# A change to a kernel

A Trainium2 kernel in raw Bass. Each change is traced through the code before it is run; then its result is given, and at the end why.

## The inputs

From the reference program:

~~~python
kernel_name = 'mk_flamingo_gated_d2_seqx_r4_644b22'
~~~

The reference program's inputs, by name, type and shape:

~~~text
x: float32 [8, 256, 256]
ctx_1024: float32 [8, 77, 256]
g_xattn: float32 [2]
g_ffn: float32 [2]
L0_xattn_Wq: float32 [256, 256]
L0_xattn_Wkv: float32 [512, 256]
L0_xattn_Wout: float32 [256, 256]
L0_xattn_bout: float32 [256]
L0_ffn_w1: float32 [8, 256, 704]
L0_ffn_w3: float32 [8, 256, 704]
L0_ffn_w2: float32 [8, 704, 256]
L1_xattn_W_q: float32 [256, 256]
L1_xattn_b_q: float32 [256]
L1_xattn_W_k: float32 [256, 256]
L1_xattn_b_k: float32 [256]
L1_xattn_W_v: float32 [256, 256]
L1_xattn_b_v: float32 [256]
L1_xattn_W_o: float32 [256, 256]
L1_xattn_b_o: float32 [256]
L1_ffn_ln_g: float32 [256]
L1_ffn_ln_b: float32 [256]
L1_ffn_Wr: float32 [256, 7]
L1_ffn_W1: float32 [7, 256, 1024]
L1_ffn_W3: float32 [7, 256, 1024]
L1_ffn_W2: float32 [7, 1024, 256]
L1_ffn_W1s: float32 [256, 1024]
L1_ffn_W3s: float32 [256, 1024]
L1_ffn_W2s: float32 [1024, 256]
~~~

## The kernel

This version passes the check below. Parts that the changes do not touch are left out, as marked.

~~~python
from contextlib import ExitStack
import numpy as np
import concourse.bass as bass
from concourse import mybir
ALU = mybir.AluOpType
ACT = mybir.ActivationFunctionType
F32 = mybir.dt.float32
F32R = mybir.dt.float32r
I32 = mybir.dt.int32
AX_X = mybir.AxisListType.X
P = 128
B, S, D = 8, 256, 256
KT = D // P
HALVES = S // P
T = B * HALVES
KV, H, HD = 77, 16, 16
HT = H // KT
SC = KV * HT
PT = -(-SC // P)
KP = PT * P // HT
E0, F0 = 8, 704
C0 = S // E0
M0 = 6
E1, F1, CAP = 7, 1024, 732
FT = F1 // P
SLOTS = E1 * CAP
TT, TR = 6, CAP // 6
HC = CAP // 2
EPS = 1e-5
PIECE = 512
Q, K, V, O = range(4)
def flamingo_program(nc, x, ctx_t, attn_w, rows, cols, gates, router_w, w_first, w_second, xe, ye, v_d, out):
    with ExitStack() as scope:
        def sem(name):
            return scope.enter_context(nc.semaphore(name))
        def psum(name, shape):
            return scope.enter_context(nc.psum_tensor(name, shape, F32))
        place = [nc.sbuf_base + (-nc.sbuf_base) % 64]
        def sb(name, shape, dt=F32):
            size = int(np.prod(shape[1:])) * 4
            t = nc.alloc_sbuf_tensor_at(name, shape, dt, offset=place[0])
            place[0] += size + (-size) % 64
            return t
        xs = sb("residual", [P, T, D])
        act_hi = sb("act_hi", [P, KT, B * S], F32R)
        act_lo = sb("act_lo", [P, KT, B * S], F32R)
        raw = sb("raw", [P, 9, PIECE])
        w_hi = sb("w_hi", [P, 12, PIECE], F32R)
        w_lo = sb("w_lo", [P, 12, PIECE], F32R)
        yh = sb("yh", [P, B, HALVES * D])
        ident = sb("ident", [P, P])
        before = sb("before", [P, P])
        ones = sb("ones", [P, P])
        head_mask = sb("head_mask", [P, HT])
        neg_half = sb("neg_half", [P, HALVES])
        eps_tile = sb("eps", [P, HALVES])
        row = sb("row", [P, 4, D])
        bias_cols = sb("bias_cols", [P, 2, 3, KT])
        gate = sb("gate", [P, 4])
        tanh_gate = sb("tanh_gate", [P, 4])
        rw = sb("rw", [P, KT, 8])
        logits = sb("logits", [P, T, 8])
        warm = sb("warm", [P, 1])
# ... lines 64 to 86 stand in the diff
        xn2 = sb("xn2", [P, HALVES, D])
        stage = sb("stage", [P, KT, S])
        o_t = sb("o_t", [P, KT, S])
        ctx_b = sb("ctx_b", [P, KT, KV])
        waited = sb("waited", [P, 1])
        stats = sb("stats", [P, HALVES, 6])
        mv = sb("mv", [P, HALVES, 2])
        rstd = sb("rstd", [P, HALVES])
        mx = sb("mx", [P, 4, HT])
        total = sb("total", [P, 4, HT])
        recip = sb("recip", [P, 4, HT])
        stats2 = sb("stats2", [P, HALVES, 6])
        mv2 = sb("mv2", [P, HALVES, 2])
        rstd2 = sb("rstd2", [P, HALVES])
        stats3 = sb("stats3", [P, HALVES, 6])
        mv3 = sb("mv3", [P, HALVES, 2])
        rstd3 = sb("rstd3", [P, HALVES])
        wa = sb("wa", [P, KT, 4, D])
        end_late = place[0]
        place[0] = late
        xe_hi = sb("xe_hi", [P, KT, CAP], F32R)
        xe_lo = sb("xe_lo", [P, KT, CAP], F32R)
# ... lines 109 to 124 left out
        end_ffn = place[0]
# ... lines 126 to 128 left out
        assert max(end_late, end_ffn) <= nc.sbuf_usable_end, (end_late, end_ffn, nc.sbuf_usable_end)
        def yg(k, t):
            if k == 1:
                return yh_rows[:, t * D:(t + 1) * D]
            n = B * S // 2 // D
# ... lines 134 to 137 left out
        bank_p = [psum(f"bank_p{i}", [P, 512]) for i in range(2)]
        banks = [bank[0][:], bank[1][:], score[0][:, 0:512], score[0][:, 512:], score[1][:, 0:512], score[1][:, 512:],
                 bank_p[0][:], bank_p[1][:]]
# ... lines 141 to 145 left out
        consts, masked, zeros, v_zero, tanh_done = sem("consts"), sem("masked"), sem("zeros"), sem("v_zero"), sem("tanh_done")
        bias_done = sem("bias_done")
        stats_done, mv_done, eps_done, rstd_done, xn_ready, xnt_psum, xnt_ready = (
            sem(n) for n in ("stats_done", "mv_done", "eps_done", "rstd_done", "xn_ready", "xnt_psum", "xnt_ready"))
# ... lines 150 to 155 left out
        k_psum, kt_ready, kb_ready, q_psum, qt_ready = (sem(n) for n in ("k_psum", "kt_ready", "kb_ready", "q_psum", "qt_ready"))
# ... lines 157 to 160 left out
        x_ffn, xb_done = sem("x_ffn"), sem("xb_done")
        hi13, lo13, hi2, lo2, lo2_first = sem("hi13"), sem("lo13"), sem("hi2"), sem("lo2"), sem("lo2_first")
        gu_psum, silu_done, gu_free, hid_hi_done, hid_ready, tail_zero = (
            sem(n) for n in ("gu_psum", "silu_done", "gu_free", "hid_hi_done", "hid_ready", "tail_zero"))
        y0_psum, y0_done, y0_first = sem("y0_psum"), sem("y0_done"), sem("y0_first")
# ... lines 166 to 177 left out
        PIECES0 = M0 * E0
        SHARED_CHUNKS = B * S // PIECE
        EARLY = SHARED_CHUNKS // 2
        GU_SHARED = M0 * E0
# ... lines 182 to 184 left out
        assert SLOTS * D % (P * B) == 0 and SLOTS * D // P // B <= B * HALVES * D
        def mm3(o, a_hi, a_lo, b_hi, b_lo, start, stop):
            nc.tensor.matmul(o, a_hi, b_hi, start=start, stop=False)
            nc.tensor.matmul(o, a_hi, b_lo, start=False, stop=False)
            return nc.tensor.matmul(o, a_lo, b_hi, start=False, stop=stop)
        def piece13_slot_load(x1, f):
            return E0 + (2 * x1 if f < 4 else x1) + 1
        def piece2_slot_load(x1, j):
            return E0 + 2 * x1 + 2
# ... lines 194 to 199 left out
        def _(sp):
            def matrix(layer, w):
                return sp.dma_start(wa[:, :, w, :], attn_w[layer, :, :, w, :].rearrange("k p n -> p k n"))
            def place_values(b, g):
                sp.wait_ge(v_ready, g + 1)
                v_g = v_d[bass.ds(g, 1), :, :].rearrange("a k n -> (a k) n")
                sp.dma_start(v_g[0:KV, :], v_rows[0:KV, bass.ds(b % 2, 1), :].rearrange("p a d -> p (a d)")).then_inc(v_out, 16)
                sp.wait_ge(v_out, 16 * g + 16)
                for dt in range(KT):
                    if not isinstance(g, int) or g > 0:
                        sp.wait_ge(pv_psum, KT * g - KT + 1 + dt)
                    for h in range(HT):
                        at = (dt * HT + h) * HD
                        sp.dma_start(v_blk[h:P:HT, dt * PT:(dt + 1) * PT, h * HD:(h + 1) * HD],
                                     v_g[:, at:at + HD].rearrange("(t k) d -> k t d", t=PT)).then_inc(v_in[dt], 16)
            def load_ctx(b):
                sp.dma_start(ctx_b[:], ctx_t[:, :, b, :].rearrange("k p n -> p k n")).then_inc(ctx_in, 16)
            zero_at = xe.rearrange("s d -> (s d)").rearrange("(p n) -> p n", p=P)
            zero_w = SLOTS * D // P // B
            def zero_slots(b):
                sp.dma_start(zero_at[:, bass.ds(b * zero_w, zero_w)], yh_rows[:, 0:zero_w]).then_inc(zero_out, 16)
            def first_pieces(layer, b):
                if layer == 0:
                    zero_slots(b)
                    if isinstance(b, int) and b == 0:
                        for m in range(M0 + 3):
                            sp.dma_start(raw[:, m, :], w_first[0, m]).then_inc(raw_in[m], 16)
            def attention_loads(layer):
                if layer == 1:
                    load_ctx(0)
                else:
                    sp.wait_ge(zeros, 1)
                if layer == 0:
                    sp.wait_ge(k_psum, 1)
# ... lines 234 to 242 stand in the diff
                    sp.wait_ge(v_psum, b + B * layer + 1)
                    load_ctx(b + 1)
                    place_values(b, b + B * layer)
                    first_pieces(layer, b)
                place_values(B - 1, B * layer + B - 1)
                first_pieces(layer, B - 1)
            sp.dma_start(xs[:, 0:HALVES, :], x[:, 0:HALVES, :]).then_inc(x_first, 16)
            sp.dma_start(gate[:], gates).then_inc(small_in, 16)
            sp.dma_start(bias_cols[:], cols).then_inc(small_in, 16)
            matrix(0, K).then_inc(wk_in, 16)
            sp.dma_start(ctx_all[:], ctx_t.rearrange("k p b n -> p k (b n)")).then_inc(ctx_all_in, 16)
            for w in (Q, V, O):
                matrix(0, w).then_inc(wa_in, 16)
            load_ctx(0)
            sp.dma_start(row[:], rows).then_inc(rows_in, 16)
            sp.dma_start(rw[:], router_w).then_inc(rows_in, 16)
            sp.dma_start(xs[:, HALVES:, :], x[:, HALVES:, :]).then_inc(x_rest, 16)
            attention_loads(0)
            def gate_up_load(e, m):
                sp.wait_ge(lo13, M0 * (e - 1) + m + 1)
                sp.dma_start(raw[:, m, :], w_first[e, m]).then_inc(raw_in[m], 16)
            def down_load(e, j):
# ... lines 265 to 268 left out
                sp.dma_start(raw[:, M0 + j, :], w_first[e, M0 + j]).then_inc(raw_in[M0 + j], 16)
            for m in range(M0):
                gate_up_load(1, m)
            with sp.Fori(0, E0 - 2) as e:
                for m in range(M0):
# ... lines 274 to 276 left out
            for j in range(3):
                down_load(E0 - 1, j)
            for m in range(M0):
                sp.wait_ge(lo13, M0 * (E0 - 1) + m + 1)
# ... lines 281 to 284 left out
            sp.wait_ge(lo2, E0)
            sp.wait_ge(lo2_first, 2 * E0)
            for f in range(M0, FT):
# ... lines 288 to 295 left out
            def pieces13(x1):
                for f in range(FT):
                    if f < 4:
                        sp.wait_ge(lo2, E0 + 4 * (x1 - 1) + f + 1)
# ... lines 300 to 302 left out
            def load_slots(e):
                rows_e = xe[bass.ds(e * CAP, CAP), :] if not isinstance(e, int) else xe[e * CAP:(e + 1) * CAP, :]
                sp.dma_start(xe_in, rows_e.rearrange("(j p) d -> p j d", p=TR)).then_inc(xe_load, 16)
            def store_outputs(e):
                sp.wait_ge(yr_copied, TT * e + TT)
                rows_e = ye[bass.ds(e * CAP, CAP), :] if not isinstance(e, int) else ye[e * CAP:(e + 1) * CAP, :]
# ... lines 309 to 332 left out
        def _(pe):
            def transpose4(o, src):
                for kt in range(KT):
                    for h in range(HALVES):
                        last = nc.tensor.transpose(o[:, kt * S + h * P:kt * S + (h + 1) * P],
                                                   src[:, h, kt * P:(kt + 1) * P], ident[:])
                return last
            def keys(layer):
                pe.wait_ge(wk_in, 16 * (layer + 1))
                pe.wait_ge(ctx_all_in, 16)
                for dt in range(KT):
                    for hf in range(2):
                        w = B * KV // 2
                        for kt in range(KT):
                            last = nc.tensor.matmul(score[dt][:, hf * 512:hf * 512 + w], wa[:, kt, K, dt * P:(dt + 1) * P],
                                                    ctx_all[:, kt, hf * w:(hf + 1) * w], start=kt == 0, stop=kt == KT - 1)
# ... lines 349 to 371 left out
            def prob_transposes(g, u):
# ... lines 373 to 375 left out
                for grp, tiles in enumerate(((0, 1, 2), (3, 4))):
                    for i, j in enumerate(tiles):
                        last = nc.tensor.transpose(bank_p[grp][:, i * P:(i + 1) * P], prob[u][:, j * P:(j + 1) * P], ident[:])
                    last.then_inc(pt_psum, 1)
            def weighted_values(g, dt):
                pe.wait_ge(pt_ready, 8 * g + 4 * dt + 4)
                pe.wait_ge(v_in[dt], 16 * HT * (g + 1))
                for j in range(PT):
                    last = nc.tensor.matmul(bank[1][:, dt * S:(dt + 1) * S], v_blk[:, dt * PT + j, :],
                                            prob_t[:, dt * PT + j, :], start=j == 0, stop=j == PT - 1)
# ... lines 386 to 393 left out
            def queries(g):
                pe.wait_ge(xnt_ready, g + 1)
                for dt in range(KT):
                    for kt in range(KT):
                        last = nc.tensor.matmul(bank[0][:, dt * S:(dt + 1) * S], wa[:, kt, Q, dt * P:(dt + 1) * P],
                                                xn_t[:, kt, :], start=kt == 0, stop=kt == KT - 1)
                last.then_inc(q_psum, 1)
            def values(g):
                pe.wait_ge(ctx_in, 16 * (g + 1))
                for kt in range(KT):
                    last = nc.tensor.matmul(bank[1][0:KV, 0:D], ctx_b[:, kt, :], wa[:, kt, V, :], start=kt == 0, stop=kt == KT - 1)
# ... lines 405 to 445 left out
            def attention(layer):
# ... lines 447 to 478 left out
                else:
                    shared_weights(0)
                    pe.wait_ge(lo_ready, B + PIECE // S)
                    pe.wait_ge(hi_ready, B + PIECE // S)
# ... lines 483 to 491 left out
            def first_layer(e):
                for m in range(M0):
                    pe.wait_ge(hi13, M0 * e + m + 1)
                    pe.wait_ge(lo13, M0 * e + m + 1)
                    pe.wait_ge(gu_free, M0 * e + m + 1)
                    for gu in range(1 if m == 0 else 2):
                        for kt in range(KT):
                            c = kt * (P if m == 0 else 2 * P) + gu * P
                            rhs = [a[:, kt, :].rearrange("p (b s) -> p b s", s=S)[:, :, bass.ds(e * C0, C0)] for a in (act_hi, act_lo)]
                            last = mm3(banks[2 + m % 3][:, gu * S:(gu + 1) * S], w_hi[:, m, c:c + P], w_lo[:, m, c:c + P],
                                       rhs[0], rhs[1], kt == 0, kt == KT - 1)
                    last.then_inc(gu_psum, 1)
                pe.wait_ge(y0_done, 2 * e + 2)
                for k in range(M0):
                    j, c = k // 2, k % 2 * D
                    pe.wait_ge(hid_ready, hid_count(M0 * e + k))
                    if k % 2 == 0:
                        pe.wait_ge(hi2, 3 * e + j + 1)
                        if j == 0:
                            pe.wait_ge(lo2, e + 1)
# ... lines 512 to 518 stand in the diff
                for gu in range(2):
                    for kt in range(KT):
                        c = kt * 2 * P + gu * P
                        last = mm3(banks[2 + 2 * (f % 2) + gu][:, 0:width], w_hi[:, f, c:c + P], w_lo[:, f, c:c + P],
                                   rhs_hi[kt], rhs_lo[kt], kt == 0, kt == KT - 1)
                last.then_inc(gu_psum, 1)
            def down(o, at, width, n=None):
                for f in range(FT):
                    j, c = FT + f // 2, f % 2 * D
                    if n is not None:
                        pe.wait_ge(hid_ready, hid_count(n + f))
                    last = mm3(o, hid_hi[:, f, at:at + width], hid_lo[:, f, at:at + width], w_hi[:, j, c:c + D], w_lo[:, j, c:c + D],
                               f == 0, f == FT - 1)
                return last
            def shared_base(c):
                return GU_SHARED + FT * c if c < EARLY else GU_LATE + FT * (c - EARLY)
            def shared_gate_up(c, f):
                n = shared_base(c) + f
                pe.wait_ge(gu_free, n + 2)
                gate_up(n, f, PIECE, *([a[:, kt, c * PIECE:(c + 1) * PIECE] for kt in range(KT)] for a in (act_hi, act_lo)))
            def shared_down(c, j):
                if 4 * c + j >= 2:
                    pe.wait_ge(ys_done, 4 * c + j - 1)
                down(bank_p[j % 2][:, 0:D], j * P, P, shared_base(c) if j == 0 else None).then_inc(ys_psum, 1)
# ... lines 543 to 545 left out
            def shared_down_weights(entry):
                pe.wait_ge(hi2, 3 * E0 + 4 * (entry + 1))
                pe.wait_ge(lo2, E0 + 4 * (entry + 1))
# ... lines 549 to 564 left out
            def expert(e, last_one):
# ... lines 566 to 578 left out
                pe.wait_ge(hi2, 3 * E0 + 4 * (e + 1) + 4)
                pe.wait_ge(lo2, E0 + 4 * (e + 1) + 4)
                for j in range(TT):
                    pe.wait_ge(hid_ready, hid_count(GU_ROUTED + 2 * FT * e + FT * (j // 3) + FT - 1))
                    if not (isinstance(e, int) and e == 0 and j < 2):
                        pe.wait_ge(yr_copied, TT * e + j - 1)
                    down(bank_p[j % 2][0:TR, 0:D], j * TR, TR).then_inc(yr_psum, 1)
# ... lines 586 to 589 left out
            pe.wait_ge(kt_ready, 2)
            with pe.Fori(0, E0) as e:
# ... lines 592 to 618 left out
        def _(act):
            def split13(slot_f, n_load, at, width=PIECE):
                act.wait_ge(raw_in[slot_f], 16 * n_load)
                nc.scalar.activation(w_hi[:, at, 0:width], raw[:, slot_f, 0:width], ACT.Copy).then_inc(hi13, 1)
            def split2(slot_j, n_load, at):
                act.wait_ge(raw_in[slot_j], 16 * n_load)
                nc.scalar.activation(w_hi[:, at, :], raw[:, slot_j, :], ACT.Copy).then_inc(hi2, 1)
            def keys():
                act.wait_ge(k_psum, 1)
                w = B * KV // 2
# ... lines 629 to 632 left out
                last.then_inc(kt_ready, 1)
# ... lines 634 to 642 left out
            def high(layer, g, b):
                act.wait_ge(stage_ready, staged(layer, g))
                nc.scalar.activation(act_hi[:, :, bass.ds(b * S, S)], stage[:], ACT.Copy).then_inc(hi_ready, 1)
            def queries(layer, g):
                act.wait_ge(q_psum, g + 1)
                for dt in range(KT):
                    nc.scalar.activation(q_t[:, dt, :], bank[0][:, dt * S:(dt + 1) * S], ACT.Identity,
                                         bias=bias_cols[:, layer, 0, dt:dt + 1]).then_inc(qt_ready, 1)
            def exps(g, u):
                act.wait_ge(sub_done, 4 * g + u + 1)
                pv = prob[u][:, 0:SC]
                nc.scalar.activation(pv, pv, ACT.Exp).then_inc(exp_done, 1)
            def probs_t(g, u):
                dt, qt = divmod(u, 2)
                for grp, (j, n) in enumerate(((0, 3), (3, 2))):
                    act.wait_ge(pt_psum, 8 * g + 2 * u + grp + 1)
                    at = dt * PT + j
                    nc.scalar.activation(prob_t[:, at:at + n, qt * P:(qt + 1) * P],
                                         bank_p[grp][:, 0:n * P].rearrange("p (j n) -> p j n", j=n), ACT.Copy).then_inc(pt_ready, 1)
            def out_t(layer, g):
                act.wait_ge(pv_psum, KT * g + KT)
                for dt in range(KT):
                    last = nc.scalar.activation(o_t[:, dt, :], bank[1][:, dt * S:(dt + 1) * S], ACT.Identity,
                                                bias=bias_cols[:, layer, 2, dt:dt + 1])
                last.then_inc(ot_ready, 1)
            def values(layer, b, n):
# ... lines 669 to 672 left out
                nc.scalar.activation(v_rows[0:KV, bass.ds(b % 2, 1), :].rearrange("p a d -> p (a d)"), bank[1][0:KV, 0:D],
                                     ACT.Copy).then_inc(v_ready, 1)
            def attention_step(layer, b, n):
# ... lines 676 to 694 left out
                if layer == 1 and n in (0, 1):
                    split13(M0 + n, piece13_slot_load(0, M0 + n), M0 + n)
# ... lines 697 to 712 left out
                elif layer == 1:
# ... lines 714 to 719 left out
            def attention(layer):
# ... lines 721 to 729 left out
                if layer == 1:
                    act.wait_ge(y0_psum, E0)
                attention_step(layer, 0, 0)
                attention_step(layer, 1, 1)
                if layer == 0:
                    for m in range(M0):
# ... lines 736 to 748 left out
                if layer == 0:
                    act.wait_ge(xn2t_psum, B)
                    nc.scalar.activation(act_hi[:, :, (B - 1) * S:], bank[0][:].rearrange("p (k s) -> p k s", k=KT), ACT.Copy).then_inc(hi_ready, 1)
# ... lines 752 to 757 left out
            def silu_of(n, buf, src, rows_n, width):
                act.wait_ge(gu_psum, n + 1)
                act.wait_ge(gu_free, n + 2)
                nc.scalar.activation(silu[0:rows_n, buf, 0:width], src, ACT.Silu).then_inc(silu_done, 1)
            def first_layer(e, i, part):
                for m in range(M0):
                    src = banks[2 + m % 3]
                    silu_of(M0 * e + m, m % 2, src[0:64, 0:S] if m == 0 else src[:, 0:S], 64 if m == 0 else P, S)
                    if m < 3:
                        split2(M0 + m, e + 1, M0 + m)
                    split13(m, e + 2, m)
                act.wait_ge(y0_psum, e + 1)
                for j in range(B // HALVES):
                    last = nc.scalar.activation(
                        yh[i * C0:(i + 1) * C0, j, bass.ds(part * D, D)], bank_p[0][j * C0:(j + 1) * C0, 0:D],
# ... lines 773 to 775 left out
                last.then_inc(y0_done, 1)
            def shared_silu(c, f):
                base = GU_SHARED + FT * c if c < EARLY else GU_LATE + FT * (c - EARLY)
                silu_of(base + f, f % 2, banks[2 + 2 * (f % 2)], P, PIECE)
# ... lines 780 to 808 left out
            per = E0 // HALVES
# ... lines 810 to 826 left out
        def _(dve):
# ... lines 828 to 841 left out
            def norm_stats(layer, b, first):
                g = b + B * layer
                if layer == 0 and isinstance(b, int) and b < 2:
                    dve.wait_ge(x_rest if b else x_first, 16)
                if layer == 1:
                    dve.wait_ge(x_ffn, b + 1)
                if not first:
                    dve.wait_ge(xn_ready, g)
                carry(g)
                row_stats(lambda h: xs_row(b, h), stats, stats_done, mv, mv_done, g)
            def normalise(src, dst, m, r, r_sem, done, g):
                dve.wait_ge(r_sem, g + 1)
                for h in range(HALVES):
                    last = nc.vector.tensor_scalar(dst[:, h, :], src(h), m[:, h, 0:1], r[:, h:h + 1], ALU.subtract, ALU.mult)
                last.then_inc(done, 1)
            def norm(layer, b, first):
                g = b + B * layer
                if not first:
                    dve.wait_ge(xnt_psum, g)
                normalise(lambda h: xs_row(b, h), xn, mv, rstd, rstd_done, xn_ready, g)
# ... lines 862 to 867 left out
            def norm3(b, g):
                dve.wait_ge(mv3_done, b + 1)
                for h in range(HALVES):
                    last = nc.vector.scalar_tensor_tensor(out=xn2[:, h, :], in0=xn2[:, h, :], scalar=mv3[:, h, 0:1], in1=row[:, 2, :],
                                                          op0=ALU.subtract, op1=ALU.mult)
# ... lines 873 to 881 left out
            def max_sub(g, u, start):
# ... lines 883 to 887 left out
                nc.vector.tensor_tensor(by_row(prob[u]), by_row(score[u % 2]), mx[:, u].unsqueeze(1).to_broadcast([P, KV, HT]),
                                        ALU.subtract).then_inc(sub_done, 1)
            def sums(g, u):
                dve.wait_ge(exp_done, 4 * g + u + 1)
                nc.vector.tensor_reduce(total[:, u], of_heads(prob[u]), AX_X, ALU.add).then_inc(sum_done, 1)
# ... lines 893 to 906 left out
            def norm3_stats(b):
                dve.wait_ge(y_ready, b + 1)
                carry(b)
                row_stats(lambda h: xn2[:, h, :], stats3, stats3_done, mv3, mv3_done, b)
            def keep_logits(b):
                dve.wait_ge(logit_psum, b + 1)
                nc.vector.tensor_copy(logits[:, bass.ds(b * HALVES, HALVES), :],
                                      bank[0][:, 0:HALVES * 8].rearrange("p (h e) -> p h e", h=HALVES)).then_inc(logit_done, 1)
            def attention_step(layer, b, n):
                g = b + B * layer
                start = layer == 0 and n == 0
                settled = n is None or n >= 2
                more = n != B - 1
                max_sub(g, 0, start)
                if layer == 1 and settled:
                    norm3(b - 2, g - 2)
                if layer == 0 and more:
# ... lines 924 to 936 stand in the diff
                sums(g, 2)
                max_sub(g, 3, start)
                if n != 0:
                    add_attention(layer, b - 1, g - 1)
                    norm2_stats(b - 1, g - 1, layer == 0 and n == 1)
                sums(g, 3)
                if n != 0:
                    norm2(layer, b - 1, g - 1, layer == 0 and n == 1)
                    if layer == 1:
                        norm3_stats(b - 1)
                if layer == 1 and n == B - 1:
                    norm3(b - 1, g - 1)
            first_batch = xs[:, 0:HALVES, :].rearrange("p a d -> p (a d)")
            def clear_attention():
                for p in prob:
                    nc.vector.memset(p[:, SC:], 0.0)
                nc.vector.memset(v_blk[:], 0.0).then_inc(v_zero, 1)
            def attention(layer):
                if layer == 1:
                    dve.wait_ge(y0_first, E0)
                    nc.vector.tensor_tensor(first_batch, first_batch, yh[:, 0, :], ALU.add).then_inc(x_ffn, 1)
                norm_stats(layer, 0, layer == 0)
                norm(layer, 0, layer == 0)
                if layer == 0:
                    dve.wait_ge(tanh_done, 1)
                    dve.wait_ge(rows_in, 32)
                    for i in range(2):
# ... lines 964 to 972 stand in the diff
                    attention_step(layer, b, None)
                attention_step(layer, B - 1, B - 1)
                g = B * layer + B - 1
                if layer == 1:
                    keep_logits(B - 2)
                add_attention(layer, B - 1, g)
                norm2_stats(B - 1, g, False)
                norm2(layer, B - 1, g, False)
                if layer == 0:
                    dve.wait_ge(k_psum, 2)
                    dve.wait_ge(kb_ready, B)
                    w = B * KV // 2
                    for dt in range(KT):
                        last = nc.vector.tensor_scalar(k_t[:, dt, :].rearrange("p (h n) -> p h n", h=2),
                                                       score[dt][:].rearrange("p (h n) -> p h n", h=2)[:, :, 0:w],
                                                       bias_cols[:, 1, 1, dt:dt + 1], None, ALU.add)
                    last.then_inc(kt_ready, 1)
                    dve.wait_ge(hi_ready, B)
                    nc.vector.tensor_tensor(act_lo[:, :, (B - 1) * S:], bank[0][:].rearrange("p (k s) -> p k s", k=KT),
                                            act_hi[:, :, (B - 1) * S:].bitcast(F32), ALU.subtract).then_inc(lo_ready, 1)
                else:
                    norm3_stats(B - 1)
                    shared_hidden(0, 0)
                    norm3(B - 1, g)
                    for f in range(1, 4):
                        shared_hidden(0, f)
                    keep_logits(B - 1)
            def product(n, buf, up, rows_n, width):
# ... lines 1001 to 1033 stand in the diff
                        yh[i * C0:(i + 1) * C0, B // HALVES + j, bass.ds(part * D, D)], bank_p[1][j * C0:(j + 1) * C0, 0:D],
                        tanh_gate[j * C0:(j + 1) * C0, 2:3], None, ALU.mult)
                last.then_inc(y0_done, 1)
            def shared_hidden(c, f):
                n = (GU_SHARED + FT * c if c < EARLY else GU_LATE + FT * (c - EARLY)) + f
                up = banks[2 + 2 * (f % 2) + 1]
                if c > 0:
# ... lines 1041 to 1047 stand in the diff
                nc.vector.scalar_tensor_tensor(out=two, in0=bank_p[j % 2][:, 0:D], scalar=tanh_gate[:, 3:4], in1=two,
                                               op0=ALU.mult, op1=ALU.add).then_inc(ys_done, 1)
            def shared(c):
                for f in range(FT):
                    shared_hidden(c, f)
                for j in range(4):
                    shared_add(c, j)
            def slots_lo(e, hf):
                for kt in range(KT):
                    dve.wait_ge(xe_hi_done, 4 * e + KT * hf + kt + 1)
                    nc.vector.tensor_tensor(xe_lo[:, kt, hf * HC:(hf + 1) * HC], bank[kt][:, 0:HC],
                                            xe_hi[:, kt, hf * HC:(hf + 1) * HC].bitcast(F32), ALU.subtract).then_inc(xe_ready, 1)
            def expert(e, last_one):
                for hf in range(2):
                    for f in range(FT):
                        hidden(GU_ROUTED + 2 * FT * e + FT * hf + f, f % 2, banks[2 + 2 * (f % 2) + 1][:, 0:HC], P, hf * HC, f, HC)
                        if hf == 1 and f == FT // 2 and not last_one:
                            slots_lo(e + 1, 0)
                if not last_one:
                    slots_lo(e + 1, 1)
                for j in range(TT):
# ... lines 1069 to 1071 left out
                    nc.vector.tensor_copy(y_out[:, j, :], bank_p[j % 2][0:TR, 0:D]).then_inc(yr_copied, 1)
            def routing_choices():
# ... lines 1074 to 1091 left out
                nc.vector.tensor_tensor(e_dif[:], top[:, 1, :], top[:, 0, :], ALU.subtract).then_inc(e_done, 1)
                return steps
            def routing_counts(steps):
# ... lines 1095 to 1101 left out
                d, at = 1, 0
                while d < 2 * T:
                    a, o = cum[at], cum[1 - at]
                    step(nc.vector.tensor_copy(o[:, 0:d, :], a[:, 0:d, :]))
                    ins = nc.vector.tensor_tensor(o[:, d:, :], a[:, d:, :], a[:, 0:2 * T - d, :], ALU.add)
                    d, at = 2 * d, 1 - at
# ... lines 1108 to 1111 left out
                assert at == 1
            def routing_slots(steps):
# ... lines 1114 to 1117 left out
                flat = pick[:].rearrange("p c t e -> p (c t) e")
                dve.wait_ge(pos_psum, 1)
                step(nc.vector.tensor_tensor(cum[0][:], bank[0][:, 0:2 * T * E1].rearrange("p (g e) -> p g e", e=E1), flat, ALU.mult))
                step(nc.vector.tensor_reduce(pos[:], cum[0][:], AX_X, ALU.add))
                step(nc.vector.tensor_tensor(cum[0][:], flat, base_e[:].unsqueeze(1).to_broadcast([P, 2 * T, E1]), ALU.mult))
                step(nc.vector.tensor_reduce(first[:], cum[0][:], AX_X, ALU.add))
                step(nc.vector.tensor_scalar(keep[:], pos[:], float(CAP), None, ALU.is_lt))
                step(nc.vector.tensor_tensor(slot[:], pos[:], first[:], ALU.add))
                step(nc.vector.scalar_tensor_tensor(out=pos[:], in0=slot[:], scalar=-float(2 * SLOTS), in1=keep[:], op0=ALU.add, op1=ALU.mult))
                step(nc.vector.tensor_scalar(slot_put[:], pos[:], float(2 * SLOTS), None, ALU.add))
                step(nc.vector.tensor_tensor(slot_get[:], slot[:], keep[:], ALU.mult))
                dve.wait_ge(e_done, 2)
                step(nc.vector.tensor_scalar(den[:], e_dif[:], 1.0, None, ALU.add))
                step(nc.vector.reciprocal(gates12[:, 0, :], den[:]))
                step(nc.vector.tensor_tensor(gates12[:, 1, :], gates12[:, 0, :], e_dif[:], ALU.mult))
                nc.vector.scalar_tensor_tensor(out=weight[:], in0=gates12[:].rearrange("p c t -> p (c t)"), scalar=tanh_gate[:, 3:4],
                                               in1=keep[:], op0=ALU.mult, op1=ALU.mult).then_inc(slots_ready, 1)
            clear_attention()
# ... lines 1136 to 1143 stand in the diff
            dve.sem_inc(gu_free, 3)
            dve.sem_inc(hid_ready, HID_FREE)
            dve.sem_inc(y0_done, 2)
            per = E0 // HALVES
            with dve.Fori(0, HALVES) as part:
                for i in range(per):
                    first_layer(per * part + i, i, part)
            attention(1)
            steps = routing_choices()
            shared_hidden(0, 4)
            routing_counts(steps)
            for f in range(5, FT):
                shared_hidden(0, f)
            steps = [0]
            routing_slots(steps)
            for j in range(4):
                shared_add(0, j)
# ... lines 1161 to 1189 left out
        def _(pool):
            def rstd_of(m, r, eps_sem, r_sem, g, m_sem):
                pool.wait_ge(m_sem, g + 1)
                nc.gpsimd.tensor_tensor(r[:], m[:, :, 1], eps_tile[:], ALU.add).then_inc(eps_sem, 1)
                pool.wait_ge(eps_sem, g + 1)
                nc.gpsimd.tensor_tensor(r[:], r[:], neg_half[:], ALU.pow).then_inc(r_sem, 1)
# ... lines 1196 to 1203 left out
            def add_first_layer(b):
                two = xs[:, bass.ds(b * HALVES, HALVES), :].rearrange("p a d -> p (a d)")
                nc.gpsimd.tensor_tensor(two, two, yh[:, bass.ds(b, 1), :].rearrange("p a n -> p (a n)"), ALU.add).then_inc(x_ffn, 1)
            def keys_blocked(b, g):
                if not isinstance(g, int) or g >= 2:
                    pool.wait_ge(s_psum, 4 * g - 4)
                    settle(pool)
                for dt in range(KT):
                    last = nc.gpsimd.tensor_tensor(
                        kb[:, b % 2, dt, :].rearrange("p (n h) -> p n h", h=HT),
                        k_t[:, dt, bass.ds(b * KV, KV)].unsqueeze(2).to_broadcast([P, KV, HT]),
                        head_mask[:].unsqueeze(1).to_broadcast([P, KV, HT]), ALU.mult)
                last.then_inc(kb_ready, 1)
            def normalise_probs(g, u):
                pool.wait_ge(recip_done, 4 * g + u + 1)
                nc.gpsimd.tensor_tensor(by_row(prob[u]), by_row(prob[u]), recip[:, u].unsqueeze(1).to_broadcast([P, KV, HT]),
                                        ALU.mult).then_inc(norm_done, 1)
            def act_low(b, g):
                pool.wait_ge(hi_ready, g + 1)
                settle(pool)
                nc.gpsimd.tensor_tensor(act_lo[:, :, bass.ds(b * S, S)], stage[:], act_hi[:, :, bass.ds(b * S, S)].bitcast(F32),
                                        ALU.subtract).then_inc(lo_ready, 1)
            def low(slot_f, at):
                return nc.gpsimd.tensor_tensor(w_lo[:, at, :], raw[:, slot_f, :], w_hi[:, at, :].bitcast(F32), ALU.subtract)
            def attention_step(layer, b, n):
# ... lines 1229 to 1242 stand in the diff
                normalise_probs(g, 1)
                if layer == 1 and more:
                    add_out_bias(layer, b + 1)
                if settled:
                    act_low(b - 2, g - 2)
                normalise_probs(g, 2)
                if layer == 1 and n in (0, 1):
                    low13(PIECES0 + M0 + n, M0 + n, M0 + n)
                if layer == 0 and settled:
                    p = bass.ds(b - 2, 1)
                    pool.wait_ge(hi13, b - 1)
                    settle(pool)
                    nc.gpsimd.tensor_tensor(w_lo[:, p, :].rearrange("p a n -> p (a n)"), raw[:, p, :].rearrange("p a n -> p (a n)"),
                                            w_hi[:, p, :].rearrange("p a n -> p (a n)").bitcast(F32), ALU.subtract).then_inc(lo13, 1)
                if n != 0:
                    rstd_of(mv2, rstd2, eps2_done, rstd2_done, g - 1, mv2_done)
                normalise_probs(g, 3)
# ... lines 1260 to 1272 stand in the diff
                    attention_step(layer, b, None)
                attention_step(layer, B - 1, B - 1)
                g = B * layer + B - 1
                act_low(B - 2, g - 1)
                if layer == 1:
                    for j in range(2):
                        low2(3 * E0 + j, j, FT + j)
                rstd_of(mv2, rstd2, eps2_done, rstd2_done, g, mv2_done)
                if layer == 1:
                    rstd_of(mv3, rstd3, eps3_done, rstd3_done, B - 1, mv3_done)
                    shared_low(0)
                    for j in range(2, 4):
                        low2(3 * E0 + j, j, FT + j)
                    shared_low(1)
                    shared_low(2)
# ... lines 1288 to 1293 stand in the diff
                nc.gpsimd.tensor_tensor(hid_lo[:, f, 0:PIECE], prod[:, f % 2, :], hid_hi[:, f, 0:PIECE].bitcast(F32),
                                        ALU.subtract).then_inc(hid_ready, 1)
            def low13(n, slot_f, at):
                pool.wait_ge(hi13, n + 1)
                low(slot_f, at).then_inc(lo13, 1)
            def low2(n, slot_j, at):
                pool.wait_ge(hi2, n + 1)
                low(slot_j, at).then_inc(lo2, 1)
            def first_layer(e):
                pool.wait_ge(hi2, 3 * e + 1)
                low(M0, M0).then_inc(lo2, 1)
                for m in range(M0):
                    low13(M0 * (e + 1) + m, m, m)
            def expert(e):
                for f in range(4):
                    low2(3 * E0 + 4 * (e + 1) + f, f, FT + f)
                for f in range(FT):
# ... lines 1311 to 1315 left out
            for e in range(E1):
                nc.gpsimd.memset(order_w[:, e:e + 1], float(E1 - e))
                nc.gpsimd.memset(base_e[:, e:e + 1], float(CAP * e))
# ... lines 1319 to 1332 left out
            with pool.Fori(0, E0) as e:
# ... lines 1334 to 1348 left out
            for j in range(4):
                low2(3 * E0 + 4 * (STREAM - 1) + j, j, FT + j)
# ... lines 1351 to 1357 left out
def kernel(**inputs):
# ... lines 1359 to 1362 left out
    def pad(t, rows):
        return np.concatenate([t, np.zeros((rows - t.shape[0],) + t.shape[1:], f32)]) if t.shape[0] < rows else t
    def attention_weights(*w):
        return np.stack([m.T for m in w], 1).reshape(KT, P, 4, D)
    def gate_up_pieces(w1, w3, n):
        g, u = (w[:, :n * P].reshape(KT, P, n, P) for w in (w1, w3))
        return [np.stack([g[:, :, f], u[:, :, f]], 2).transpose(1, 0, 2, 3).reshape(P, PIECE) for f in range(n)]
    def down_pieces(w2, n):
        w = pad(w2, n * 2 * P).reshape(n, 2, P, D)
        return [w[j].transpose(1, 0, 2).reshape(P, PIECE) for j in range(n)]
# ... lines 1373 to 1383 left out
    def on_rows(*v):
        return np.broadcast_to(np.stack(v), (P, len(v), v[0].shape[0]))
    def columns(v):
        return v.reshape(KT, P).T
    arrays = {
        "x_d": a["x"].reshape(T, P, D).transpose(1, 0, 2),
        "ctx_d": a["ctx_1024"].reshape(B * KV, D).T.reshape(KT, P, B, KV),
# ... lines 1391 to 1402 left out
    ins = [nc.dram_tensor(k, v.shape, F32, kind="ExternalInput").ap() for k, v in arrays.items()]
# ... lines 1404 to 1409 left out
    return np.asarray(r.results[0]["out_d"]).transpose(1, 0, 2).reshape(B, S, D)
~~~

## The check

Each version is built for the chip and then run in the instruction-level simulator with its race detector on. The run must end, and the outputs must be finite and agree with the reference within bounds. A version can fail by a data race, a semaphore race, a deadlock, NaN or inf, wrong values, a read of memory that it has not written, or a refusal by the build. The simulator fills memory that was never written with NaN and refuses most reads of bytes that still belong to an earlier tile.

## Change 1, to the kernel above

~~~diff
--- before.py
+++ after.py
@@ -64,23 +64,28 @@
         order_w = sb("order_w", [P, E1])
         base_e = sb("base_e", [P, E1])
         phase = place[0]
+        prob = [sb(f"prob{u}", [P, PT * P]) for u in range(4)]
+        v_blk = sb("v_blk", [P, KT * PT, P])
+        ctx_all = sb("ctx_all", [P, KT, B * KV])
+        first_ffn_end = phase + 4 * PIECE * 4 + 2 * M0 * S * 4
+        assert place[0] <= first_ffn_end
+        place[0] = first_ffn_end
         xn = sb("xn", [P, HALVES, D])
         xn_t = sb("xn_t", [P, KT, S])
         q_t = sb("q_t", [P, KT, S])
-        ctx_all = sb("ctx_all", [P, KT, B * KV])
+        v_rows = sb("v_rows", [P, 2, D])
         kb = sb("kb", [P, 2, KT, SC])
-        v_rows = sb("v_rows", [P, 2, D])
-        v_blk = sb("v_blk", [P, KT * PT, P])
-        prob = [sb(f"prob{u}", [P, PT * P]) for u in range(4)]
         prob_t = sb("prob_t", [P, KT * PT, S])
-        first_hidden_end = phase + 4 * PIECE * 4 + (FT + M0) * CAP * 4
-        assert place[0] <= first_hidden_end
-        place[0] = first_hidden_end
         k_t = sb("k_t", [P, KT, B * KV])
         end_attention = place[0]
         place[0] = phase
         silu = sb("silu", [P, 2, PIECE])
         prod = sb("prod", [P, 2, PIECE])
+        first_hid = place[0]
+        first_hid_hi = sb("first_hid_hi", [P, M0, S], F32R)
+        first_hid_lo = sb("first_hid_lo", [P, M0, S], F32R)
+        assert place[0] == first_ffn_end
+        place[0] = first_hid
         hid_hi = sb("hid_hi", [P, FT, CAP], F32R)
         hid_lo = sb("hid_lo", [P, FT, CAP], F32R)
         place[0] = late = max(place[0], end_attention)
@@ -234,9 +239,9 @@
                     matrix(1, K).then_inc(wk_in, 16)
                     sp.dma_start(v_d[:, KV:, :], yh_rows[0:2 * B, 0:(KP - KV) * D].rearrange("g (k n) -> g k n", k=KP - KV)).then_inc(v_pad, 16)
                     sp.wait_ge(v_pad, 16)
-                sp.wait_ge(v_zero, layer + 1)
                 sp.wait_ge(v_psum, B * layer + 1)
                 load_ctx(1)
+                sp.wait_ge(v_zero, layer + 1)
                 place_values(0, B * layer)
                 first_pieces(layer, 0)
                 with sp.Fori(1, B - 1) as b:
@@ -512,7 +517,7 @@
                         else:
                             pe.wait_ge(lo2_first, 2 * e + j)
                     for h in range(HALVES):
-                        last = mm3(bank_p[h][:, 0:D], hid_hi[:, k, h * P:(h + 1) * P], hid_lo[:, k, h * P:(h + 1) * P],
+                        last = mm3(bank_p[h][:, 0:D], first_hid_hi[:, k, h * P:(h + 1) * P], first_hid_lo[:, k, h * P:(h + 1) * P],
                                    w_hi[:, M0 + j, c:c + D], w_lo[:, M0 + j, c:c + D], k == 0, k == M0 - 1)
                 last.then_inc(y0_psum, 1)
             def gate_up(n, f, width, rhs_hi, rhs_lo):
@@ -924,13 +929,13 @@
                     norm_stats(layer, b + 1, False)
                 sums(g, 0)
                 max_sub(g, 1, start)
-                if layer == 1 and more:
+                if layer == 1 and more and n != 0:
                     norm_stats(layer, b + 1, False)
                 if layer == 0 and more:
                     norm(layer, b + 1, False)
                 max_sub(g, 2, start)
                 sums(g, 1)
-                if layer == 1 and more:
+                if layer == 1 and more and n != 0:
                     norm(layer, b + 1, False)
                 if layer == 1 and settled:
                     keep_logits(b - 2)
@@ -964,9 +969,11 @@
                         last = nc.vector.tensor_scalar(row[:, i, :], row[:, i, :], tanh_gate[:, i:i + 1], None, ALU.mult)
                     last.then_inc(bias_done, 1)
                 if layer == 1:
+                    norm_stats(1, 1, False)
                     dve.wait_ge(y0_done, 2 * E0 + 2)
                     clear_attention()
                     dve.wait_ge(v_zero, 2)
+                    norm(1, 1, False)
                 attention_step(layer, 0, 0)
                 attention_step(layer, 1, 1)
                 with dve.Fori(2, B - 1) as b:
@@ -1001,33 +1008,33 @@
                 dve.wait_ge(silu_done, n + 1)
                 dve.wait_ge(hid_ready, hid_count(n - 2))
                 nc.vector.tensor_tensor(prod[0:rows_n, buf, 0:width], silu[0:rows_n, buf, 0:width], up, ALU.mult).then_inc(gu_free, 1)
-            def hidden_high(n, buf, rows_n, at, f, width):
+            def hidden_high(n, buf, rows_n, hi):
                 dve.wait_ge(gu_free, n + 4)
-                nc.vector.tensor_copy(hid_hi[0:rows_n, f, at:at + width], prod[0:rows_n, buf, 0:width]).then_inc(hid_hi_done, 1)
-            def hidden_low(n, buf, rows_n, at, f, width):
+                nc.vector.tensor_copy(hi, prod[0:rows_n, buf, 0:hi.shape[-1]]).then_inc(hid_hi_done, 1)
+            def hidden_low(n, buf, rows_n, hi, lo):
                 dve.wait_ge(hid_hi_done, n + 1)
-                nc.vector.tensor_tensor(hid_lo[0:rows_n, f, at:at + width], prod[0:rows_n, buf, 0:width],
-                                        hid_hi[0:rows_n, f, at:at + width].bitcast(F32), ALU.subtract).then_inc(hid_ready, 1)
+                nc.vector.tensor_tensor(lo, prod[0:rows_n, buf, 0:hi.shape[-1]], hi.bitcast(F32), ALU.subtract).then_inc(hid_ready, 1)
             def hidden(n, buf, up, rows_n, at, f, width):
                 product(n, buf, up, rows_n, width)
-                hidden_high(n, buf, rows_n, at, f, width)
-                hidden_low(n, buf, rows_n, at, f, width)
+                hidden_high(n, buf, rows_n, hid_hi[0:rows_n, f, at:at + width])
+                hidden_low(n, buf, rows_n, hid_hi[0:rows_n, f, at:at + width], hid_lo[0:rows_n, f, at:at + width])
             def first_layer(e, i, part):
                 def tile(m):
-                    return M0 * e + m, m % 2, 64 if m == 0 else P
+                    rows_n = 64 if m == 0 else P
+                    return M0 * e + m, m % 2, rows_n, first_hid_hi[0:rows_n, m, :]
                 for m in range(M0):
-                    n, buf, rows_n = tile(m)
+                    n, buf, rows_n, hi = tile(m)
                     src = banks[2 + m % 3]
                     product(n, buf, src[64:P, 0:S] if m == 0 else src[:, S:2 * S], rows_n, S)
                     if m > 0:
-                        hidden_low(*tile(m - 1), 0, m - 1, S)
-                    hidden_high(n, buf, rows_n, 0, m, S)
+                        hidden_low(*tile(m - 1), first_hid_lo[0:64 if m == 1 else P, m - 1, :])
+                    hidden_high(n, buf, rows_n, hi)
                     if 2 <= m <= 3:
                         j = m - 1
                         dve.wait_ge(hi2, 3 * e + j + 1)
                         nc.vector.tensor_tensor(w_lo[:, M0 + j, :], raw[:, M0 + j, :], w_hi[:, M0 + j, :].bitcast(F32),
                                                 ALU.subtract).then_inc(lo2_first, 1)
-                hidden_low(*tile(M0 - 1), 0, M0 - 1, S)
+                hidden_low(*tile(M0 - 1), first_hid_lo[:, M0 - 1, :])
                 dve.wait_ge(y0_psum, e + 1)
                 for j in range(B // HALVES):
                     last = nc.vector.tensor_scalar(
@@ -1041,7 +1048,7 @@
                     hidden(n, f % 2, up, P, 0, f, PIECE)
                 else:
                     product(n, f % 2, up, P, PIECE)
-                    hidden_high(n, f % 2, P, 0, f, PIECE)
+                    hidden_high(n, f % 2, P, hid_hi[:, f, 0:PIECE])
             def shared_add(c, j):
                 dve.wait_ge(ys_psum, 4 * c + j + 1)
                 two = xs[:, 4 * c + j, :]
@@ -1136,8 +1143,8 @@
             dve.wait_ge(v_zero, 1)
             attention(0)
             dve.wait_ge(k_psum, 2)
-            for t in (hid_hi, hid_lo):
-                last = nc.vector.memset(t[64:P, 0, 0:S].bitcast(F32), 0.0)
+            for t in (first_hid_hi, first_hid_lo):
+                last = nc.vector.memset(t[64:P, 0, :].bitcast(F32), 0.0)
             last.then_inc(tail_zero, 1)
             dve.wait_ge(tail_zero, 1)
             dve.wait_ge(zero_out, 16 * B)
@@ -1229,14 +1236,16 @@
                 g = b + B * layer
                 settled = n is None or n >= 2
                 more = n != B - 1
-                if layer == 1 and more:
+                if layer == 1 and n == 0:
+                    rstd_of(mv, rstd, eps_done, rstd_done, g + 1, mv_done)
+                elif layer == 1 and more:
                     add_first_layer(b + 1)
                 if layer == 0 and more:
                     rstd_of(mv, rstd, eps_done, rstd_done, g + 1, mv_done)
                 normalise_probs(g, 0)
                 if more:
                     keys_blocked(b + 1, g + 1)
-                if layer == 1 and more:
+                if layer == 1 and more and n != 0:
                     rstd_of(mv, rstd, eps_done, rstd_done, g + 1, mv_done)
                 if layer == 0 and more:
                     add_out_bias(layer, b + 1)
@@ -1260,13 +1269,15 @@
                 if layer == 1 and n != 0:
                     rstd_of(mv3, rstd3, eps3_done, rstd3_done, b - 1, mv3_done)
             def attention(layer):
+                if layer == 1:
+                    pool.wait_ge(y0_done, 2 * E0 + 2)
+                    add_first_layer(1)
                 rstd_of(mv, rstd, eps_done, rstd_done, B * layer, mv_done)
                 pool.wait_ge(bias_done, 1)
-                if layer == 1:
-                    pool.wait_ge(y0_done, 2 * E0 + 2)
                 add_out_bias(layer, 0)
-                pool.wait_ge(kt_ready, layer + 1)
-                keys_blocked(0, B * layer)
+                if layer == 0:
+                    pool.wait_ge(kt_ready, 1)
+                    keys_blocked(0, 0)
                 attention_step(layer, 0, 0)
                 attention_step(layer, 1, 1)
                 with pool.Fori(2, B - 1) as b:
@@ -1288,6 +1299,9 @@
                     act_low(B - 1, g)
                     for f in range(3, FT):
                         shared_low(f)
+                else:
+                    pool.wait_ge(kt_ready, 2)
+                    keys_blocked(0, B)
             def shared_low(f):
                 n = GU_SHARED + f
                 pool.wait_ge(hid_hi_done, n + 1)
~~~

### Trace

1. Hunks in order.
   - SBUF map: `prob`, `v_blk`, `ctx_all` move to the start of `phase`. `first_ffn_end` follows, then `xn`, `xn_t`, `q_t`, `v_rows`, `kb`, `prob_t`, `k_t`. New `first_hid_hi/lo` [P, 6, 256] F32R follow `prod`.
   - SP: the `v_zero` wait moves behind `v_psum` and `load_ctx(1)`.
   - PE `first_layer`: reads `first_hid_*`.
   - DVE `attention_step`: no `norm_stats`/`norm` in layer 1 at n = 0.
   - DVE `attention(1)`: `norm_stats(1, 1)` before the clearing, `norm(1, 1)` after it.
   - DVE `hidden_high/low`, `first_layer`, `shared_hidden`: pass APs. The tail memset goes to `first_hid_*`.
   - Pool step: at n = 0 in layer 1, `rstd_of` for g + 1 replaces `add_first_layer`, and the later `rstd_of` is skipped.
   - Pool `attention`: `y0_done` wait and `add_first_layer(1)` come first; `keys_blocked(0, 8)` moves to the end of layer 0.

2. Space. HT = 8, SC = 616, PT = 5. Offsets from `phase`: four `prob` of 2560 end at 10240, `v_blk` at 15360, `ctx_all` (4928) at 20288. `first_ffn_end` = 8192 + 12288 = 20480, so the first assert holds. `silu` and `prod` end at 8192, and two `first_hid` of 6144 end at 20480, so the equality assert holds. `xn`, `xn_t`, `q_t`, `v_rows` end at 28672, `kb` (9856) at 38528, `prob_t` at 48768, `k_t` at 53696. `hid_hi` and `hid_lo` (23424 each) end at 55040. The old `k_t` ended at 49184 + 4928 = 54112, so `late` is 55040 both before and after; nothing grows.

3. Does the first feed-forward write over live attention data? It writes bytes 0 to 20480: `prob`, `v_blk`, `ctx_all`. `ctx_all` is last read by `keys(1)`, and DVE passes `k_psum` 2 before the tail memset. `v_blk` and `prob` of g = 7 are read before the output product that DVE's `add_attention(0, 7)` uses. ACT's `silu` write follows `gu_psum`, raised by PE after those reads, since matmuls start and complete in program order. `kb` and `k_t` lie above 20480. The overlap is covered.

4. Does the shared feed-forward collide at the end of layer 1? `silu`/`prod` now lie on `prob0..3`; `hid_hi` f = 0 takes 8192 to 10240, inside `prob3`; f = 1 takes 11120 to 13168, inside `v_blk`. Their last readers are the PE transposes and `weighted_values` of g = 15. `silu_of` waits `gu_psum`, `product` waits `silu_done`, and `shared_low` waits `hid_hi_done`: a chain from PE. The exact PE order inside `attention` is left out; the printed chain shows no gap.

5. The tail rows. Tile m = 0 writes 64 rows, while PE reads all 128 of `first_hid_*[:, 0]`. `memset(t[64:P, 0, :].bitcast(F32), 0.0)` fills the rest under the new names, and `tail_zero` is waited. Widths: `hi.shape[-1]` is 256, PIECE or HC, matching the old `width`.

6. `keys_blocked(0, 8)` at the end of layer 0. It waits `kt_ready` 2 and `s_psum` 4·8−4 = 28, so the scores of g = 6, the previous user of `kb` slot 0, are done. DVE's `kt_ready` 2 needs `kb_ready` 8, given by g = 0..7, so there is no cycle. Step 0 of layer 1 then blocks g = 9, with `s_psum` 32. The order is sound.

7. SP. `load_ctx(1)` needs only `v_psum` 9, since `ctx_b` is read by PE alone. `place_values(0, 8)` still follows `v_zero` 2, so no DMA enters `v_blk` before it is cleared.

8. Moved norm of g = 9. `norm_stats(1, 1)` waits `xn_ready` 9, raised by `norm(1, 0)`, so `mv` is free. Pool `rstd_of` g = 9 waits `mv_done` 10, which lies behind `xn_ready` 9, so `rstd` is free as well. `norm(1, 1)` waits `xnt_psum` 9 and `rstd_done` 10. Pool reaches that `rstd_of` before `normalise_probs(8, 0)`, so DVE is not waiting on its own later work. The body of `add_out_bias` and PE's order are left out; no cycle shows.

9. Who raises `x_ffn`, and in what order? DVE raises it after `first_batch += yh[:, 0, :]`, and Pool raises it in `add_first_layer`. Waits are `dve.wait_ge(x_ffn, b + 1)`. Before the change, Pool's first increment lay behind `rstd_of(..., B * layer, mv_done)`, which waits `mv_done` 9. That comes from `norm_stats(1, 0)`, itself behind the wait `x_ffn` ≥ 1. So only DVE's increment could meet that wait.

10. After the change, Pool runs `pool.wait_ge(y0_done, 2 * E0 + 2)`, then `add_first_layer(1)` with its increment, and only then `rstd_of`. Is there another edge from DVE's batch 0 addition to it? `y0_done` = 18 consists of `sem_inc` 2, eight from ACT and eight from DVE; the last DVE one belongs to `first_layer(7)`, before the batch 0 addition. DVE itself waits `y0_first` 8, then adds. Nothing joins the two additions. They touch different batches, so the bytes do not collide, but both increments feed one semaphore.

11. DVE's next wait is `x_ffn` ≥ 1. From 0, DVE's own increment reaches 1, and so does Pool's. If Pool's comes first, `row_stats` reads `xs` batch 0 while DVE's own addition may not have landed. The Trainium skill, on the Vector engine, says the drain between ops does not make a same-engine read-after-write safe without a semaphore, so program order does not close this. Pool is slower on a two-input addition (1.96× at N = 2048), so DVE's increment probably arrives first; that is timing, not an edge.

12. Is the wait for 2 sound? Both increments are needed, so yes. `x_ffn` 3 comes from Pool's step 1, behind `recip_done` of g = 8, which follows DVE's wait for 2. The ambiguity is at value 1 alone. `y0_done`, also fed by two engines, differs: PE's waits and the final ones ask for the full count, with each round gated by `y0_psum`.

13. Weighing. Space, tails, key blocking and the moved norm hold in the printed lines. The fault is the wait `x_ffn` ≥ 1, which two unordered increments from DVE and Pool can meet. The missing order exists on every schedule, even where the values come out right, because Pool's increment is not ordered with DVE's wait. The data race behind it needs Pool to win. The forecast is that the race detector reports a semaphore race on `x_ffn` at the start of layer 1.

Verdict before the run: it fails with a semaphore race (chance of passing: 9 in 100).

### Result

The version failed with a semaphore race.

~~~text
SemaphoreRace: DVE (I-6080) waits for semaphore $172 x_ffn >= 1, which can be met by DVE (I-6078) (incremented it to 1) and also by Pool (I-7586) (incremented it to 2): on hardware the wait may pass after either.
~~~

## Trying a fix

Steps 10 and 11 found this fault: DVE's wait I-6080 for `x_ffn` >= 1 is meant for DVE's I-6078, but Pool's I-7586, the increment in the moved `add_first_layer(1)`, can meet it too. A repair must order Pool's increment behind DVE's.

~~~diff
--- before.py
+++ after.py
@@ -1272,4 +1272,5 @@
                 if layer == 1:
                     pool.wait_ge(y0_done, 2 * E0 + 2)
+                    pool.wait_ge(x_ffn, 1)
                     add_first_layer(1)
                 rstd_of(mv, rstd, eps_done, rstd_done, B * layer, mv_done)
~~~

Pool's increment now follows Pool's wait for DVE's, so it is ordered after the increment that I-6080 counts and cannot replace it. No cycle arises: DVE's batch 0 addition needs `y0_first` 8 and nothing that Pool does later. Counts and space stay as they were. The remaining risk is a second fault, for example in the left-out `add_out_bias` or PE's order around the earlier norm; steps 6 and 8 make it unlikely. Chance of passing: 85 in 100.

The patched version passed the check.

The pass confirms that ordering Pool's increment behind DVE's removes the report and that no second fault shows in the simulator; the patched version was not run on a chip. The patch cures the fault. It gives up the overlap of Pool's batch 1 addition with DVE's batch 0 addition. The try's sentence that a repair must order Pool's increment behind DVE's is too strict: a separate semaphore for one of the engines would also do. The forecast's remark on `add_out_bias` and PE's order rests on left-out lines.

## Why change 1 failed

A wait for at least a count is safe from an increment that it did not count if that increment is ordered after the wait, or after the increments that the wait counted. This rule decides the case. Before the change the first form held: Pool's increment stood in step 0, behind `rstd_of` and `mv_done` 9, which DVE raises only past its wait. The patch supplies the second form.

A chip could be harmed: if Pool's increment came first, `row_stats` could read batch 0 of `xs` before DVE's addition landed, and the Trainium skill says the Vector engine's drain does not make a same-engine read-after-write safe. No run here shows that harm.

The trace in hindsight. The verdict before the run was right. Steps 9 to 11 decided it, and they hold. Recounted: 53696 for the end of `k_t`, 55040 for `late`, 2 + 8 + 8 = 18 for `y0_done`, and 28 for `s_psum` all hold. The result settles the doubt about value 1. The pass of the patched version, which keeps the new layout, moved norm and early key blocking, supports steps 2 to 8 in the simulator, though no run tested those hunks alone. Steps 4 and 8 leaned on left-out PE order and the body of `add_out_bias`. Step 11's remark that Pool probably arrives second was a timing guess, consistent with the message's order.

To carry over. When an increment of a semaphore with more than one source is moved earlier, list every wait that does not count it and find the edge that keeps the moved increment behind that wait or behind the increments that the wait counts. An edge that came only from a wait which the increment used to follow is lost with the move.
